# A change to a kernel

A Trainium2 kernel in raw Bass. Each change is traced through the code before it is run; then its result is given, and at the end why.

## The inputs

The reference program's inputs, by name, type and shape:

~~~text
x: float32 [3750, 256]
src: int32 [120000]
dst: int32 [120000]
edge_type_8: int32 [120000]
L0_gnn_conv_weights: float32 [8, 4, 256, 64]
L0_gnn_attn_l: float32 [8, 4, 64]
L0_gnn_attn_r: float32 [8, 4, 64]
L0_gnn_h_bias: float32 [256]
L0_mix_w_qkv: float32 [256, 1536]
L0_mix_w_out: float32 [512, 256]
L0_mix_b_out: float32 [256]
L0_ffn_attention_mask: float32 [8, 1, 1, 512]
L0_ffn_wr: float32 [256, 1]
L0_ffn_br: float32 [1]
L0_ffn_w1: float32 [256, 1024]
L0_ffn_b1: float32 [1024]
L0_ffn_w2: float32 [1024, 256]
L0_ffn_b2: float32 [256]
~~~

## The kernel

This version passes the check below. Parts that the changes do not touch are left out, as marked.

~~~python
import concourse.bass as bass
from concourse import mybir
from contextlib import ExitStack
NODES, DIM = 3750, 256
P = 128
NODE_TILES = -(-NODES // P)
NODES_PAD = NODE_TILES * P
RELS, HEADS, HEAD_DIM = 8, 4, 64
HEAD_COLS = HEAD_DIM + 1
ROW = HEADS * HEAD_COLS
EDGES = 120000
CHUNK_COLS = 15
SLOTS = 3
CHUNK_EDGES = P * CHUNK_COLS
CHUNKS = -(-EDGES // CHUNK_EDGES)
EDGES_PAD = CHUNKS * CHUNK_EDGES
CE = CHUNK_COLS * HEADS
MIX_HEADS, MIX_DIM = 8, 64
INNER = MIX_HEADS * MIX_DIM
HIDDEN = 4 * DIM
HID_TILES = HIDDEN // P
SELECTED = NODES // 2 - 1
GROUP_TILES = 3
GROUPS = NODE_TILES // GROUP_TILES
GROUP_TOKENS = GROUP_TILES * P
ITERS = CHUNKS // SLOTS
KV_ITERS = NODE_TILES // 2
MIX_ITERS = ITERS - KV_ITERS
MIX_TILES = NODE_TILES // MIX_ITERS
SEARCH_ROW = 336
SEARCH_ROWS = EDGES_PAD // SEARCH_ROW
PART_EDGES = EDGES_PAD // P
PIECE = 105
PIECES = PART_EDGES // PIECE
EPS = 1e-5
SLOPE = 0.2
BIG = 1e38
# ... lines 38 to 40 left out
def gps_layer(nc, a, out):
    f32, i32, bf16 = mybir.dt.float32, mybir.dt.int32, mybir.dt.bfloat16
    ALU, ACT, AX = mybir.AluOpType, mybir.ActivationFunctionType, mybir.AxisListType
    ds = bass.ds
    ctx = ExitStack()
    with ctx:
        def sb(name, shape, dt=f32, where=ctx):
            return where.enter_context(nc.sbuf_tensor(name, shape, dt))
        def sem(name):
            return ctx.enter_context(nc.semaphore(name))
        def dram(name, shape):
            return nc.dram_tensor(name, shape, f32, kind="Internal").ap()
# ... lines 53 to 68 left out
        ET = CHUNKS * CHUNK_COLS
# ... lines 70 to 80 left out
        psum = ctx.enter_context(nc.psum_tensor("psum", [P, 8, 512], f32))
        def tile_of(tensor, t):
            return tensor[:, ds(t, 1), :].rearrange("p o d -> p (o d)")
        def moments(dve, then, lo, hi, eps=EPS):
            b, t, u, m = bn[:, lo:hi], ln_t[:, lo:hi], ln_u[:, lo:hi], ln_mean[:, lo:hi]
            dve.tensor_tensor(t, b[:, :, 1], b[:, :, 4], ALU.subtract)
            dve.tensor_tensor(u, b[:, :, 2], b[:, :, 5], ALU.add)
            then(dve.tensor_tensor(m, b[:, :, 1], b[:, :, 4], ALU.add))
            dve.tensor_scalar(m, m, 0.5, None, ALU.mult)
            then(dve.tensor_tensor(t, t, t, ALU.mult))
            then(dve.tensor_scalar(u, u, 1.0 / DIM, eps, ALU.mult, ALU.add))
            then(dve.scalar_tensor_tensor(u, t, 0.25, u, ALU.mult, ALU.add))
        row_first_in, flat_in, edges_in, conv_in = (sem(n) for n in ("row_first_in", "flat_in", "edges_in", "conv_in"))
        attn_in = [sem("attn_l_in"), sem("attn_r_in")]
        x_in = [sem("x_in0"), sem("x_in1"), sem("x_in2")]
        const_ready, setup_done, std_ready = sem("const_ready"), sem("setup_done"), sem("std_ready")
        xn_ready, xt_psum, xt_ready = sem("xn_ready"), sem("xt_psum"), sem("xt_ready")
        logit_psum, logit_ready, logits_stored = sem("logit_psum"), sem("logit_ready"), sem("logits_stored")
        feat_psum, feat_ready = sem("feat_psum"), sem("feat_ready")
        store = [sem("store0"), sem("store1")]
        zeroed, rows_found = sem("zeroed"), [sem("rows_found0"), sem("rows_found1")]
        firsts_shifted, scattered, start_in = sem("firsts_shifted"), sem("scattered"), sem("start_in")
        piece_in, piece_done, piece_stored = [sem("piece_in0"), sem("piece_in1")], sem("piece_done"), [sem("piece_stored0"), sem("piece_stored1")]
        tile_seen, staged_seen = sem("tile_seen"), sem("staged_seen")
        HALF = NODE_TILES // 2
        LOGITS = RELS * HEADS
        LOGIT_TILES = 6
        X_PARTS = 3
        PART_TILES = NODE_TILES // X_PARTS
        marks = {}
        with ExitStack() as st:
# ... lines 112 to 116 left out
            xn = sb("xn", [P, LOGIT_TILES, DIM], f32, st)
            xt = sb("xt", [P, LOGIT_TILES, 2, P], f32, st)
            zeros = sb("zeros", [P, PART_EDGES // 3], f32, st)
            pieces = sb("pieces", [P, 3, PIECE * LOGITS], f32, st)
# ... lines 121 to 144 left out
            def _(dve):
                done = [0]
                def then(ins):
                    done[0] += 1
                    ins.then_inc(setup_done, 1)
                    dve.wait_ge(setup_done, done[0])
# ... lines 151 to 164 left out
                def search_rows(h):
                    ts = slice(h * HALF, (h + 1) * HALF)
                    then(dve.tensor_tensor(lower_row, row_first[:].unsqueeze(1).to_broadcast([P, HALF, SEARCH_ROWS]),
                                           node_id[:, ts].unsqueeze(2).to_broadcast([P, HALF, SEARCH_ROWS]), ALU.is_lt))
                    then(dve.tensor_reduce(row_of[:, ts], lower_row, AX.X, ALU.add))
                    then(dve.tensor_scalar(row_of[:, ts], row_of[:, ts], -1.0, 0.0, ALU.add, ALU.max))
                    then(dve.tensor_copy(row_idx[:, ts], row_of[:, ts]))
                    marks["rows %d" % h] = done[0]
# ... lines 173 to 217 left out
                then(dve.tensor_tensor(next_mask[:], dst, after, ALU.is_equal))
                def cols(tile):
                    return tile.rearrange("p (t c) -> p t c", c=CHUNK_COLS)
                for mask, open_, pass_, run, edge, far, order in (
                        (prev_mask, prev_open, prev_pass, first_run, 0, CHUNK_COLS - 1, 1),
# ... lines 223 to 239 left out
                for i in range(PIECES):
                    z = i % 2
                    piece = pieces[:, z].rearrange("p (e j) -> p e j", j=LOGITS)
                    picked = pieces[:, 2].rearrange("p (e j) -> p e j", j=LOGITS)
                    part = slice(i * PIECE, (i + 1) * PIECE)
                    dve.tensor_tensor(kind_is[:], kind_f[:, part].unsqueeze(2).to_broadcast([P, PIECE, RELS]),
                                      kind_no[:].unsqueeze(1).to_broadcast([P, PIECE, RELS]), ALU.is_equal)
                    dve.wait_ge(piece_in[z], 16 * (i // 2 + 1))
                    for j in range(LOGITS):
                        last = dve.tensor_tensor_scan(out=piece[:, :, j], data0=keep[:, part], data1=piece[:, :, j],
                                                      initial=carry[:, j:j + 1], op0=ALU.mult, op1=ALU.add)
                    then(last)
# ... lines 252 to 295 left out
            def _(pool):
                pool.memset(ident[:], 0.0).then_inc(const_ready, 1)
                for tile, pattern, step in ((iota_free, [[1, P]], 0), (block_base, [[P, NODE_TILES + 1]], 0),
                                            (node_id, [[P, NODE_TILES]], 1), (kind_no, [[1, RELS]], 0)):
                    pool.iota(tile[:], pattern=pattern, base=0, channel_multiplier=step,
                              allow_small_or_imprecise_dtypes=True).then_inc(const_ready, 1)
                pool.wait_ge(const_ready, 5)
                pool.affine_select(out=ident[:], in_=ident[:], compare_op=ALU.not_equal, fill=1.0, base=0,
                                   pattern=[[-1, P]], channel_multiplier=1).then_inc(const_ready, 2)
                def gather(out_, table_, idx, rows_, signal):
                    pool.indirect_dma_start(out=out_, out_offset=None, in_=table_,
                                            in_offset=bass.IndirectOffsetOnAxis(ap=idx, axis=0),
                                            bounds_check=rows_ - 1, oob_is_err=True).then_inc(signal, 16)
                for t in range(NODE_TILES):
                    if t % HALF == 0:
# ... lines 311 to 321 left out
            def _(act):
# ... lines 323 to 328 left out
                def norm(t, u):
                    act.wait_ge(xt_psum, t + 1)
                    nc.scalar.activation(xn[:, u], tile_of(x_res, t), ACT.Identity, bias=ln_shift[:, ds(t, 1)],
                                         scale=ln_rstd[:, ds(t, 1)]).then_inc(xn_ready, 1)
                def evacuate(n, u):
                    act.wait_ge(xt_psum, n + 1 + LOGIT_TILES)
                    nc.scalar.copy(xt[:, u], psum[:, u, 0:2 * P].rearrange("p (k n) -> p k n", k=2)).then_inc(xt_ready, 1)
                def logit_tiles(i, ahead=True):
                    for u in range(LOGIT_TILES):
                        evacuate(i * LOGIT_TILES + u, u)
                    for u in range(LOGIT_TILES if ahead else 0):
                        norm((i + 1) * LOGIT_TILES + u, u)
                    act.wait_ge(logit_psum, i + 1)
                    nc.scalar.copy(er_all[:, ds(i * LOGIT_TILES, LOGIT_TILES), :].rearrange("p t j -> p (t j)"),
                                   psum[:, 6, 0:LOGIT_TILES * LOGITS]).then_inc(logit_ready, 1)
                for u in range(LOGIT_TILES):
# ... lines 345 to 348 left out
                def norm2(t, u):
                    act.wait_ge(xt_psum, t + NODE_TILES + LOGIT_TILES - 1)
                    nc.scalar.activation(xn[:, u], tile_of(x_res, t), ACT.Identity, bias=ln_shift[:, ds(t, 1)],
                                         scale=ln_rstd[:, ds(t, 1)]).then_inc(xn_ready, 1)
                def tile(t, u, ahead):
                    if ahead:
                        norm2(t + 1, 1 - u)
                    act.wait_ge(store[u], (t // 2 if isinstance(t, int) else i_now[0]) * 16 + 16)
                    for r in range(RELS):
                        act.wait_ge(feat_psum, RELS * t + r + 1)
                        nc.scalar.copy(table[:, u, r], psum[:, 2 + r % 4, 0:ROW]).then_inc(feat_ready, 1)
                        if r == RELS // 2 and ahead:
                            evacuate(t + 1 + NODE_TILES, 1 - u)
                    act.wait_ge(feat_ready, RELS * t + RELS + 4)
                    act.dma_start(features.rearrange("(t n r) c -> t n (r c)", r=RELS, n=P)[ds(t, 1)].rearrange("o n c -> (o n) c"),
                                  table[:, u].rearrange("p r c -> p (r c)")).then_inc(store[u], 16)
# ... lines 365 to 367 left out
                with act.Fori(0, NODE_TILES // 2 - 1) as i:
                    i_now[0] = i
                    for u in range(2):
                        tile(i * 2 + u, u, True)
                tile(NODE_TILES - 2, 0, True)
                tile(NODE_TILES - 1, 1, False)
                for u in range(2):
                    act.wait_ge(store[u], 16 * (NODE_TILES // 2) + 16)
            @block.tensor
            def _(pe):
                pe.sem_inc(xt_psum, LOGIT_TILES)
                pe.wait_ge(const_ready, 7)
                pe.sem_inc(logit_ready, 1)
                def transposes(t, u):
                    pe.wait_ge(xn_ready, t + 1)
                    for k in range(2):
                        last = nc.tensor.transpose(psum[:, u, k * P:(k + 1) * P], xn[:, u, k * P:(k + 1) * P], ident[:])
                    last.then_inc(xt_psum, 1)
                pe.wait_ge(setup_done, marks["dst weights"])
                with pe.Fori(0, NODE_TILES // LOGIT_TILES) as i:
                    for u in range(LOGIT_TILES):
                        transposes(i * LOGIT_TILES + u, u)
                    pe.wait_ge(logit_ready, i + 1)
                    for u in range(LOGIT_TILES):
                        pe.wait_ge(xt_ready, i * LOGIT_TILES + u + 1)
                        for k in range(2):
                            last = nc.tensor.matmul(psum[:, 6, u * LOGITS:(u + 1) * LOGITS], xt[:, u, k], conv_er[:, k],
                                                    start=(k == 0), stop=(k == 1))
                    last.then_inc(logit_psum, 1)
                def tile(t, u, ahead):
                    pe.wait_ge(xt_ready, t + NODE_TILES + 1)
                    for r in range(RELS):
                        pe.wait_ge(feat_ready, RELS * t + r + 1)
                        for k in range(2):
                            last = nc.tensor.matmul(psum[:, 2 + r % 4, 0:ROW], xt[:, u, k],
                                                    conv[:, k, r * HEADS:(r + 1) * HEADS, :].rearrange("p h c -> p (h c)"),
                                                    start=(k == 0), stop=(k == 1))
                        last.then_inc(feat_psum, 1)
                        if r == RELS // 4 and ahead:
                            transposes(t + 1 + NODE_TILES, 1 - u)
                transposes(NODE_TILES, 0)
                pe.wait_ge(setup_done, marks["src weights"])
                with pe.Fori(0, NODE_TILES // 2 - 1) as i:
                    for u in range(2):
                        tile(i * 2 + u, u, True)
                tile(NODE_TILES - 2, 0, True)
                tile(NODE_TILES - 1, 1, False)
        PREP = 12
        gathered = [sem(f"gathered{u}") for u in range(SLOTS)]
        er_in = [sem(f"er_in{u}") for u in range(SLOTS)]
        idx_staged, chunk_free, chunk_done, prep, er_seen = (sem(n) for n in ("idx_staged", "chunk_free", "chunk_done", "prep", "er_seen"))
        decay_psum, masks_ready, masks_free, masks_psum, tails_psum, masks_copied, carries_psum, exp_ready = sem("decay_psum"), sem("masks_ready"), sem("masks_free"), sem("masks_psum"), sem("tails_psum"), sem("masks_copied"), sem("carries_psum"), sem("exp_ready")
        onehot_ready, sums_psum = sem("onehot_ready"), sem("sums_psum")
        first_step, extra_added = sem("first_step"), sem("extra_added")
        main_init, mixw_in, bias_in, centred = sem("main_init"), sem("mixw_in"), sem("bias_in"), sem("centred")
        xnb_ready, xtb_psum, xtb_ready, kv_psum = sem("xnb_ready"), sem("xtb_psum"), sem("xtb_ready"), sem("kv_psum")
        squares_ready, v_ready, var_ready, stdb_ready = sem("squares_ready"), sem("v_ready"), sem("var_ready"), sem("stdb_ready")
        rk_ready, k_ready, dots_psum, dots_added = sem("rk_ready"), sem("k_ready"), sem("dots_psum"), sem("dots_added")
        wq_psum, wq_ready, g_psum, g_ready, eff_psum, eff_ready = (sem(n) for n in ("wq_psum", "wq_ready", "g_psum", "g_ready", "eff_psum", "eff_ready"))
        dots_masked, mix_psum, mix_added = sem("dots_masked"), sem("mix_psum"), sem("mix_added")
        PAIRS = MIX_HEADS // 2
        TAILS, SMALL, SUMS, MORE, KEYS, VALUES = 0, 1, 2, 5, 6, 7
        with ExitStack() as st:
            rows = sb("rows", [P, SLOTS, CHUNK_COLS, ROW], f32, st)
            er = sb("er", [P, SLOTS, CHUNK_COLS, HEADS], f32, st)
            idx_now = sb("idx_now", [P, SLOTS, CHUNK_COLS], i32, st)
            onehot = sb("onehot", [P, SLOTS + 1, CHUNK_COLS, P], f32, st)
            e = sb("e", [P, CE], f32, st)
            lin = sb("lin", [P, CE], f32, st)
            mask_f = sb("mask_f", [P, SLOTS, CE], f32, st)
            mask_b = sb("mask_b", [P, SLOTS, CE], f32, st)
            max_f = sb("max_f", [P, CE], f32, st)
            max_b = sb("max_b", [P, CE], f32, st)
            seg_max = sb("seg_max", [P, CE], f32, st)
            reach_f = sb("reach_f", [P, CE], f32, st)
            reach_b = sb("reach_b", [P, CE], f32, st)
            pass_now = sb("pass_now", [P, SLOTS, 2, HEADS], f32, st)
            pass_t = sb("pass_t", [HEADS, 2 * P], f32, st)
            carry_f = sb("carry_f", [HEADS, SLOTS, P + 1], f32, st)
            carry_b = sb("carry_b", [HEADS, P + 1], f32, st)
            from_prev = sb("from_prev", [P, HEADS], f32, st)
            ones_row = sb("ones_row", [P, CE], f32, st)
            arg = sb("arg", [P, CE + HEADS], f32, st)
            ex = sb("ex", [P, CE + HEADS], f32, st)
            decay = sb("decay", [1, SLOTS, HEADS], f32, st)
            factor = sb("factor", [P, HEADS], f32, st)
            wqkv = sb("wqkv", [P, 2, 3 * INNER], f32, st)
            wout = sb("wout", [P, PAIRS, DIM], f32, st)
            bias = sb("bias", [1, 2, DIM], f32, st)
            bsum = sb("bsum", [1, DIM], f32, st)
            ones_b = sb("ones_b", [1, P], f32, st)
            hmean = sb("hmean", [P, 2, 2 * MIX_HEADS], f32, st)
            xn = sb("xnb", [P, 2, DIM], f32, st)
            xt = sb("xtb", [P, 2, 2, P], f32, st)
            kv_work = sb("kv_work", [P, 6, INNER], f32, st)
            squares, ks, vs = kv_work[:, 0:2], kv_work[:, 2:4], kv_work[:, 4:6]
            wqt = kv_work[:, 0:2].rearrange("p a n -> p (a n)").rearrange("p (a k n) -> p a k n", a=PAIRS, k=2)
            g = kv_work[:, 2:4].rearrange("p a n -> p (a n)").rearrange("p (a n) -> p a n", a=PAIRS)
# ... lines 466 to 472 left out
            def schedule(each):
                eng, body, between = each
                with eng.Fori(0, KV_ITERS) as i:
                    for u in range(SLOTS):
                        body(i * SLOTS + u, i, u, "kv", True)
                between()
                with eng.Fori(KV_ITERS, ITERS - 1) as i:
                    for u in range(SLOTS):
                        body(i * SLOTS + u, i, u, "mix", True)
                for u in range(SLOTS):
                    body((ITERS - 1) * SLOTS + u, ITERS - 1, u, "mix", u < SLOTS - 1)
            def mix_tiles(i, u):
                for j in range(2 * u, min(2 * u + 2, MIX_TILES)):
                    yield (i - KV_ITERS) * MIX_TILES + j, j % 2
            @block.sync
            def _(sp):
                sp.dma_start(wqkv[:], a["wqkv"].rearrange("(k p) n -> p k n", p=P)).then_inc(mixw_in, 16)
                sp.dma_start(wout[:], a["wout"].rearrange("(k p) n -> p k n", p=P)).then_inc(mixw_in, 16)
                sp.dma_start(bias[:, 0], a["h_bias"].rearrange("(o n) -> o n", o=1)).then_inc(bias_in, 16)
# ... lines 492 to 501 left out
            def _(pool):
                pool.sem_inc(chunk_free, SLOTS)
                with pool.Fori(0, ITERS) as i:
                    for u in range(SLOTS):
# ... lines 506 to 510 left out
                        for c in range(CHUNK_COLS):
                            pool.indirect_dma_start(out=rows[:, u, c], out_offset=None, in_=features,
                                                    in_offset=bass.IndirectOffsetOnAxis(ap=idx_now[:, u, c:c + 1], axis=0),
                                                    bounds_check=NODES_PAD * RELS - 1, oob_is_err=True).then_inc(gathered[u], 16)
            def hc(tile, n=CE):
                return tile[:, 0:n].rearrange("p (h c) -> p h c", h=HEADS)
            def by_head(edge_data, t):
                return edge_data[:, ds(t * CHUNK_COLS, CHUNK_COLS)].unsqueeze(1).to_broadcast([P, HEADS, CHUNK_COLS])
            @block.vector
            def _(dve):
# ... lines 521 to 532 left out
                dve.wait_ge(mixw_in, 32)
                wkv = [wqkv[:, k, INNER:3 * INNER].rearrange("p (h d) -> p h d", d=MIX_DIM) for k in range(2)]
                for k in range(2):
                    dve.tensor_reduce(hmean[:, k], wkv[k], AX.X, ALU.add).then_inc(centred, 1)
# ... lines 537 to 544 left out
                def after(t, n):
                    dve.wait_ge(prep, PREP * t + n)
# ... lines 547 to 560 left out
                def across(t, u):
                    dve.wait_ge(tails_psum, t + 1)
                    dve.tensor_tensor_scan(out=carry_f[:, u, 1:P + 1], data0=pass_t[:, 0:P], data1=psum[0:HEADS, TAILS, 0:P],
                                           initial=carry_f[:, u, 0:1], op0=ALU.add, op1=ALU.max)
                    dve.tensor_tensor_scan(out=carry_b[:, 0:P][:, ::-1], data0=pass_t[:, P:2 * P][:, ::-1],
                                           data1=psum[0:HEADS, TAILS, P:2 * P][:, ::-1],
                                           initial=-BIG, op0=ALU.add, op1=ALU.max).then_inc(prep, 1)
# ... lines 568 to 589 left out
                def blocks(t, u):
                    for j in range(0 if u == 0 else 2, 3):
                        first_of[u + j] = dve.value_load(last_block[P - 1:P, ds(t + j, 1)], min_val=0, max_val=NODE_TILES - 1)
                    return first_of[u], first_of[u + 1], first_of[u + 2]
                def one_hot(z, t, b):
                    dve.scalar_tensor_tensor(onehot[:, z], iota_free[:].unsqueeze(1).to_broadcast([P, CHUNK_COLS, P]),
                                             block_base[:, ds(b, 1)],
                                             dst_f[:, ds(t * CHUNK_COLS, CHUNK_COLS)].unsqueeze(2).to_broadcast([P, CHUNK_COLS, P]),
                                             ALU.add, ALU.is_equal).then_inc(onehot_ready, 1)
                def block_sums(b):
                    return acc[:, ds(b, 1)].rearrange("p o h c -> p (o h) c")
                def get_factor(t):
                    dve.wait_ge(first_step, 2 * t + 1)
                    dve.wait_ge(decay_psum, t + 1)
                    dve.tensor_scalar(factor[:], psum[:, SMALL, 16:16 + HEADS], 1.0, None, ALU.add).then_inc(first_step, 1)
                def add_first(t, u, b):
                    dve.wait_ge(sums_psum, t + b + 1)
                    dve.wait_ge(first_step, 2 * t + 2)
                    dve.wait_ge(extra_added, b + 1)
                    sums = block_sums(b)
                    for h in range(HEADS):
                        last = dve.scalar_tensor_tensor(sums[:, h, :], sums[:, h, :], factor[:, h:h + 1],
                                                        psum[:, SUMS + u, h * HEAD_COLS:(h + 1) * HEAD_COLS], ALU.mult, ALU.add)
                    last.then_inc(first_step, 1)
                def add_last(t, first, last):
                    with dve.If(first < last):
                        dve.wait_ge(sums_psum, t + last + 1)
                        dve.tensor_tensor(block_sums(last), block_sums(last),
                                          psum[:, MORE, 0:ROW].rearrange("p (h c) -> p h c", h=HEADS), ALU.add).then_inc(extra_added, 1)
                def kv_variance(k, z):
                    dve.wait_ge(squares_ready, 2 * k + 2)
                    dve.tensor_reduce(kv_var[:], squares.rearrange("p a (h d) -> p (a h) d", d=MIX_DIM), AX.X,
                                      ALU.add).then_inc(var_ready, 1)
                    dve.wait_ge(var_ready, 3 * k + 1)
                    dve.tensor_scalar(kv_var[:], kv_var[:], 1.0 / MIX_DIM, EPS, ALU.mult, ALU.add).then_inc(var_ready, 1)
                    dve.wait_ge(var_ready, 3 * k + 2)
                    dve.tensor_tensor(kv_prod[:], kv_var[:, 0:MIX_HEADS], kv_var[:, MIX_HEADS:], ALU.mult).then_inc(var_ready, 1)
                def kv_scale(k, z):
                    dve.wait_ge(stdb_ready, k + 1)
                    dve.reciprocal(rk[:], rk[:]).then_inc(rk_ready, 1)
                    dve.wait_ge(rk_ready, k + 1)
                    keys = ks[:, z].rearrange("p (h d) -> p h d", d=MIX_DIM)
                    dve.tensor_tensor(keys, keys, rk[:].unsqueeze(2).to_broadcast([P, MIX_HEADS, MIX_DIM]), ALU.mult).then_inc(k_ready, 1)
                def kv_add(n):
                    dve.wait_ge(dots_psum, n + 1)
                    flat_dots = dots[:].rearrange("p a b -> p (a b)")
                    dve.tensor_tensor(flat_dots, flat_dots, psum[:, TAILS, :], ALU.add).then_inc(dots_added, 1)
# ... lines 637 to 639 left out
                numerators(0, 0)
                def body(t, i, u, phase, more):
                    before, first, last = blocks(t, u)
                    k = i * 2 + u - 1
# ... lines 644 to 656 left out
                    if more:
                        one_hot((u + 1) % SLOTS, t + 1, last)
                        with dve.If(last < first + 2):
                            across(t + 1, (u + 1) % SLOTS)
                    if phase == "kv" and u:
                        kv_variance(k, u - 1)
                    if more:
# ... lines 664 to 667 left out
                    dve.sem_inc(chunk_done, 1)
                    if phase == "kv" and u:
                        kv_scale(k, u - 1)
                    if phase == "kv" and u != 1:
                        kv_add(i * 2 + u // 2)
                def between():
                    kv_add(NODE_TILES)
                    dve.wait_ge(dots_added, NODE_TILES + 2)
                    for lo in (0, MIX_DIM):
                        dve.tensor_scalar(dots_diag[lo:lo + MIX_DIM, :, lo:lo + MIX_DIM], dots[lo:lo + MIX_DIM, :, lo:lo + MIX_DIM],
                                          1.0 / NODES, None, ALU.mult).then_inc(dots_masked, 1)
                    dve.wait_ge(g_psum, 1)
                    dve.tensor_copy(g.rearrange("p a b -> p (a b)").rearrange("p (a b) -> p a b", a=2), psum[:, KEYS:KEYS + 2, :]).then_inc(g_ready, 1)
                    dve.wait_ge(eff_psum, 1)
                    dve.tensor_copy(eff[:].rearrange("p a b -> p (a b)"), psum[:, TAILS, :]).then_inc(eff_ready, 1)
                def mixed_body(t, i, u, phase, more):
                    body(t, i, u, phase, more)
                    if phase == "mix":
                        pair = list(mix_tiles(i, u))
                        dve.wait_ge(mix_psum, pair[-1][0] + 1)
                        for n, z in pair:
                            dve.tensor_tensor(tile_of(x_res, n), tile_of(x_res, n), psum[:, VALUES, z * DIM:(z + 1) * DIM],
                                              ALU.add).then_inc(mix_added, 1)
                schedule((dve, mixed_body, between))
                add_last(CHUNKS - 1, first_of[SLOTS], first_of[SLOTS + 1])
            @block.scalar
            def _(act):
                def norm(n, t, z):
                    act.wait_ge(xtb_psum, n + 1)
                    nc.scalar.activation(xn[:, z], tile_of(x_res, t), ACT.Identity, bias=ln_shift[:, ds(t, 1)],
                                         scale=ln_rstd[:, ds(t, 1)]).then_inc(xnb_ready, 1)
                def evacuate(n, through, z, bank, at):
                    act.wait_ge(xtb_psum, through + 2)
                    nc.scalar.copy(xt[:, z], psum[:, bank, at:at + 2 * P].rearrange("p (k n) -> p k n", k=2)).then_inc(xtb_ready, 1)
                def masks(t, u):
                    nc.scalar.copy(hc(mask_f[:, u]), by_head(prev_mask, t))
                    nc.scalar.copy(hc(mask_b[:, u]), by_head(next_mask, t))
                    nc.scalar.copy(pass_now[:, u, 0], prev_pass[:, ds(t, 1)].to_broadcast([P, HEADS]))
                    nc.scalar.copy(pass_now[:, u, 1], next_pass[:, ds(t, 1)].to_broadcast([P, HEADS])).then_inc(masks_ready, 1)
                def open_masks(t):
                    act.wait_ge(masks_psum, t + 1)
                    nc.scalar.copy(pass_t[:], psum[0:HEADS, TAILS, 2 * P:4 * P]).then_inc(masks_copied, 1)
                def exponentials(t, u):
                    act.wait_ge(prep, PREP * t + 2)
                    act.sem_inc(masks_free, 1)
                    nc.scalar.copy(rows[:, u, :, HEAD_DIM::HEAD_COLS], ones_row[:].rearrange("p (c h) -> p c h", h=HEADS))
                    act.wait_ge(prep, PREP * t + 10)
                    nc.scalar.activation(ex[:], arg[:], ACT.Exp).then_inc(exp_ready, 1)
                act.wait_ge(main_init, 8)
                masks(0, 0)
                open_masks(0)
                masks(1, 1)
                exponentials(0, 0)
                def body(t, i, u, phase, more):
                    k = i * 2 + u
                    ahead = more and (u < SLOTS - 2 or not isinstance(t, int))
                    pair = [(n + NODE_TILES, n, z) for n, z in mix_tiles(i, u)] if phase == "mix" else []
                    if phase == "kv" and u < 2:
                        norm(k, k, u)
                    for n, tile, z in pair:
                        norm(n, tile, z)
                    if more:
                        open_masks(t + 1)
                    if phase == "kv" and u < 2:
                        evacuate(k, k + 1, u, VALUES, 0)
                    for n, tile, z in pair:
                        evacuate(n, pair[-1][0] + 1, z, KEYS, z * DIM)
                    if more:
                        exponentials(t + 1, (u + 1) % SLOTS)
                    if ahead:
                        masks(t + 2, (u + 2) % SLOTS)
                    if phase == "kv" and u:
                        act.wait_ge(var_ready, 3 * (k - 1) + 3)
                        nc.scalar.activation(rk[:], kv_prod[:], ACT.Sqrt).then_inc(stdb_ready, 1)
                    if phase == "kv" and u < 2:
                        act.wait_ge(kv_psum, k + 1)
                        for j in range(2):
                            nc.scalar.activation(squares[:, j], psum[:, KEYS + j, :], ACT.Square).then_inc(squares_ready, 1)
                        nc.scalar.copy(ks[:, u], psum[:, KEYS, :])
                        nc.scalar.copy(vs[:, u], psum[:, VALUES, :]).then_inc(v_ready, 1)
                def between():
                    act.wait_ge(wq_psum, 1)
                    nc.scalar.copy(wqt.rearrange("p a k n -> p (a k n)").rearrange("p (b n) -> p b n", b=2),
                                   psum[:, KEYS:KEYS + 2, :]).then_inc(wq_ready, 1)
                schedule((act, body, between))
            @block.tensor
            def _(pe):
                pe.sem_inc(xtb_psum, 2)
                pe.sem_inc(mix_added, 1)
                pe.sem_inc(chunk_done, 1)
                pe.sem_inc(v_ready, 1)
                pe.sem_inc(k_ready, 1)
                pe.wait_ge(main_init, 8)
                def mask_tails(t, u):
                    pe.wait_ge(masks_ready, t + 1)
                    for j in range(2):
                        last = nc.tensor.matmul(psum[0:HEADS, TAILS, (2 + j) * P:(3 + j) * P], pass_now[:, u, j], ident[:], start=True, stop=True)
                    last.then_inc(masks_psum, 1)
                def tails(t):
                    pe.wait_ge(prep, PREP * t + 4)
                    pe.wait_ge(masks_copied, t + 1)
                    for j, tile in enumerate((hc(max_f)[:, :, CHUNK_COLS - 1], hc(max_b)[:, :, 0])):
                        last = nc.tensor.matmul(psum[0:HEADS, TAILS, j * P:(j + 1) * P], tile, ident[:], start=True, stop=True)
                    last.then_inc(tails_psum, 1)
                def carries(t, u):
                    pe.wait_ge(prep, PREP * t + 6)
                    nc.tensor.matmul(psum[:, SMALL, 0:HEADS], carry_f[:, u, 0:P], ident[0:HEADS, 0:HEADS], start=True, stop=True)
                    nc.tensor.matmul(psum[:, SMALL, HEADS:2 * HEADS], carry_b[:, 1:P + 1], ident[0:HEADS, 0:HEADS],
                                     start=True, stop=True).then_inc(carries_psum, 1)
                def products(n, z):
                    pe.wait_ge(v_ready, n + 1)
                    pe.wait_ge(k_ready, n + 1)
                    for j in range(PAIRS):
                        last = nc.tensor.matmul(psum[:, TAILS, j * P:(j + 1) * P], vs[:, z, j * P:(j + 1) * P],
                                                ks[:, z, j * P:(j + 1) * P], start=True, stop=True)
                    last.then_inc(dots_psum, 1)
                def step(t, u, b, z, bank, between=lambda c: None):
                    pe.wait_ge(onehot_ready, t + b + 1)
                    if z < SLOTS:
                        pe.wait_ge(prep, PREP * t + PREP)
                    for c in range(CHUNK_COLS):
                        last = nc.tensor.matmul(psum[:, bank, 0:ROW], onehot[:, z, c], rows[:, u, c],
                                                start=(c == 0), stop=(c == CHUNK_COLS - 1))
                        between(c)
                    last.then_inc(sums_psum, 1)
                first_of = {}
                mask_tails(0, 0)
                tails(0)
                carries(0, 0)
                pe.wait_ge(centred, 6)
                def transposes(n, z, bank, at):
                    pe.wait_ge(xnb_ready, n + 1)
                    for j in range(2):
                        last = nc.tensor.transpose(psum[:, bank, at + j * P:at + (j + 1) * P], xn[:, z, j * P:(j + 1) * P], ident[:])
                    last.then_inc(xtb_psum, 1)
                def body(t, i, u, phase, more):
                    if u == 0:
                        first_of[0] = pe.value_load(last_block[P - 1:P, ds(t + 1, 1)], min_val=0, max_val=NODE_TILES - 1)
                    first_of[u + 1] = pe.value_load(last_block[P - 1:P, ds(t + 2, 1)], min_val=0, max_val=NODE_TILES - 1)
                    first, last_b = first_of[u], first_of[u + 1]
                    k = i * 2 + u
                    pair = list(mix_tiles(i, u)) if phase == "mix" else []
                    def mix():
                        if pair:
                            pe.wait_ge(mix_added, pair[0][0] + 1)
                        for n, z in pair:
                            pe.wait_ge(xtb_ready, n + NODE_TILES + 1)
                            nc.tensor.matmul(psum[:, VALUES, z * DIM:(z + 1) * DIM], ones_b[:], bsum[:], start=True, stop=False)
                            for half in range(2):
                                last = nc.tensor.matmul(psum[:, VALUES, z * DIM:(z + 1) * DIM], xt[:, z, half], eff[:, half],
                                                        start=False, stop=(half == 1))
                            last.then_inc(mix_psum, 1)
                    def between_products(c):
                        if c == 7:
                            pe.wait_ge(chunk_done, t + 1)
                            nc.tensor.matmul(psum[:, SMALL, 16:16 + HEADS], onehot[0:1, u, 0, :], decay[:, u],
                                             start=True, stop=True).then_inc(decay_psum, 1)
                        if more and c == 0:
                            if phase == "kv" and u != 2:
                                pe.wait_ge(dots_added, i * 2 + u + 1)
                            mask_tails(t + 1, (u + 1) % SLOTS)
                        if more and c == 3:
                            tails(t + 1)
                        if c == 5 and phase == "kv" and u < 2:
                            transposes(k, u, VALUES, 0)
                        if c == 5:
                            for n, z in pair:
                                transposes(n + NODE_TILES, z, KEYS, z * DIM)
                        if more and c == 8:
                            carries(t + 1, (u + 1) % SLOTS)
                        if c == CHUNK_COLS - 4 and phase == "kv" and u != 1:
                            products(i * 2 + u // 2, 1 - u // 2)
                        if c == CHUNK_COLS - 2:
                            mix()
                    step(t, u, first, u, SUMS + u, between_products)
                    with pe.If(first < last_b):
                        with pe.Fori(first + 1, last_b + 1) as b:
                            step(t, u, b, SLOTS, MORE)
                    pe.wait_ge(sums_psum, t + last_b + 1)
                    pe.sem_inc(chunk_free, 1)
                    if phase == "kv" and u < 2:
                        pe.wait_ge(xtb_ready, k + 1)
                        for j in range(2):
                            for half in range(2):
                                last = nc.tensor.matmul(psum[:, KEYS + j, :], xt[:, u, half], wqkv[:, half, (1 + j) * INNER:(2 + j) * INNER],
                                                        start=(half == 0), stop=(half == 1))
                        last.then_inc(kv_psum, 1)
                def between():
                    pe.wait_ge(dots_added, NODE_TILES + 1)
                    products(NODE_TILES, 1)
                    for j in range(PAIRS):
                        for half in range(2):
                            n = (2 * j + half) * P
                            last = nc.tensor.transpose(psum[:, KEYS + n // 512, n % 512:n % 512 + P], wqkv[:, half, j * P:(j + 1) * P], ident[:])
                    last.then_inc(wq_psum, 1)
                    pe.wait_ge(dots_masked, 2)
                    pe.wait_ge(wq_ready, 1)
                    for j in range(PAIRS):
                        n = j * DIM
                        last = nc.tensor.matmul(psum[:, KEYS + n // 512, n % 512:n % 512 + DIM], dots_diag[:, j], wout[:, j], start=True, stop=True)
                    last.then_inc(g_psum, 1)
                    pe.wait_ge(g_ready, 1)
                    for half in range(2):
                        for j in range(PAIRS):
                            last = nc.tensor.matmul(psum[:, TAILS, half * DIM:(half + 1) * DIM], wqt[:, j, half], g[:, j],
                                                    start=(j == 0), stop=(j == PAIRS - 1))
                    last.then_inc(eff_psum, 1)
                    pe.wait_ge(eff_ready, 1)
                schedule((pe, body, between))
        tail_step, ln2_std, wts_in, small_in = sem("tail_step"), sem("ln2_std"), sem("wts_in"), sem("small_in")
        wt_psum, wt_ready, w_stored, w_row_in = sem("wt_psum"), sem("wt_ready"), sem("w_stored"), sem("w_row_in")
        xf_staged, xf_psum, xf_ready = sem("xf_staged"), sem("xf_psum"), sem("xf_ready")
        h_psum, h_ready, y_psum, y_ready, ones_ready = (sem(n) for n in ("h_psum", "h_ready", "y_psum", "y_ready", "ones_ready"))
        out_ready, out_stored = sem("out_ready"), sem("out_stored")
        LN_PARTS = ((0, GROUP_TILES), (GROUP_TILES, 3 * GROUP_TILES), (3 * GROUP_TILES, NODE_TILES))
        OUT_TILES = 5
        with ExitStack() as st:
            w1 = sb("w1", [P, 2, HIDDEN], f32, st)
            w2 = sb("w2", [P, HID_TILES, DIM], f32, st)
            b1 = sb("b1", [P, HID_TILES], f32, st)
            wr = sb("wr", [P, DIM], f32, st)
            br = sb("br", [P, 1], f32, st)
            b2 = sb("b2", [1, DIM], f32, st)
# ... lines 891 to 910 left out
            def _(dve):
                done = [0]
                def then(ins):
                    done[0] += 1
                    ins.then_inc(tail_step, 1)
                    dve.wait_ge(tail_step, done[0])
                x_heads = flat_x.rearrange("p (t d) -> p t d", d=HEAD_DIM)
                then(dve.tensor_scalar(rden[:], heads[:, :, HEAD_DIM], 1e-30, None, ALU.max))
                then(dve.reciprocal(rden[:], rden[:]))
                for part, (lo, hi) in enumerate(LN_PARTS):
                    hs = slice(lo * HEADS, hi * HEADS)
                    then(dve.tensor_tensor(heads[:, hs, 0:HEAD_DIM], heads[:, hs, 0:HEAD_DIM],
# ... lines 923 to 930 left out
                    moments(dve, then, lo, hi)
                    marks["variance %d" % part] = done[0]
                    dve.wait_ge(ln2_std, part + 1)
                    then(dve.reciprocal(ln_rstd[:, lo:hi], ln_rstd[:, lo:hi]))
                    with dve.Fori(lo // GROUP_TILES, hi // GROUP_TILES) as i:
# ... lines 936 to 939 left out
                    done[0] += hi - lo
                    marks["xn %d" % part] = done[0]
                    dve.wait_ge(tail_step, done[0])
                dve.wait_ge(small_in, 64)
# ... lines 944 to 996 left out
            def _(pool):
                pool.memset(ones[:], 1.0).then_inc(ones_ready, 1)
                pool.memset(lower[:], 1.0).then_inc(ones_ready, 1)
                pool.wait_ge(ones_ready, 2)
                pool.affine_select(out=lower[:], in_=lower[:], compare_op=ALU.is_gt, fill=0.0, base=0,
                                   pattern=[[-1, P]], channel_multiplier=1).then_inc(ones_ready, 1)
            @block.scalar
            def _(act):
                def root(part):
                    lo, hi = LN_PARTS[part]
                    act.wait_ge(tail_step, marks["variance %d" % part])
                    nc.scalar.activation(ln_rstd[:, lo:hi], ln_u[:, lo:hi], ACT.Sqrt).then_inc(ln2_std, 1)
                def stage(g):
                    for j in range(GROUP_TILES):
                        act.wait_ge(xf_psum, GROUP_TILES * g + j + 1)
                        nc.scalar.copy(xf[:, j], tile_of(xn2, g * GROUP_TILES + j)).then_inc(xf_staged, 1)
                def evacuate(g):
                    for j in range(GROUP_TILES):
                        act.wait_ge(xf_psum, GROUP_TILES * g + j + 1 + GROUP_TILES)
                        nc.scalar.copy(xft[:, :, j * P:(j + 1) * P], psum[:, j % 2, 0:2 * P].rearrange("p (k n) -> p k n", k=2)).then_inc(xf_ready, 1)
                def group(g, more=True, part=None):
                    for c in range(HID_TILES):
                        if c == HID_TILES // 2 and part is not None:
                            root(part)
                            act.wait_ge(tail_step, marks["xn %d" % part])
                        if c == HID_TILES // 2 and more:
                            stage(g + 1)
                        act.wait_ge(h_psum, HID_TILES * g + c + 1)
# ... lines 1025 to 1028 left out
                    for j in range(GROUP_TILES):
                        act.wait_ge(y_psum, GROUP_TILES * g + j + 1)
                        nc.scalar.copy(tile_of(y_all, g * GROUP_TILES + j), psum[:, 4 + j % 2, 0:DIM]).then_inc(y_ready, 1)
                root(0)
                act.wait_ge(tail_step, marks["xn 0"])
                stage(0)
                evacuate(0)
                act.wait_ge(small_in, 64)
                group(0, part=1)
                group(1)
                group(2, part=2)
                act.wait_ge(wt_psum, 1)
                nc.scalar.copy(weight_t[:], psum[0:NODE_TILES, 7, 0:P]).then_inc(wt_ready, 1)
                with act.Fori(3, GROUPS - 1) as g:
                    group(g)
                group(GROUPS - 1, False)
            @block.tensor
            def _(pe):
                pe.sem_inc(xf_psum, GROUP_TILES)
                def transposes(g):
                    for j in range(GROUP_TILES):
                        pe.wait_ge(xf_staged, GROUP_TILES * g + j + 1)
                        if j == 2:
                            pe.wait_ge(xf_ready, GROUP_TILES * g + 1)
                        for k in range(2):
                            last = nc.tensor.transpose(psum[:, j % 2, k * P:(k + 1) * P], xf[:, j, k * P:(k + 1) * P], ident[:])
                        last.then_inc(xf_psum, 1)
                def group(g, more=True):
                    pe.wait_ge(xf_ready, GROUP_TILES * g + GROUP_TILES)
                    for c in range(HID_TILES):
                        if c >= 2:
                            pe.wait_ge(h_ready, HID_TILES * g + c - 1)
                        for k in range(2):
                            last = nc.tensor.matmul(psum[:, 2 + c % 2, 0:GROUP_TOKENS], w1[:, k, c * P:(c + 1) * P], xft[:, k],
                                                    start=(k == 0), stop=(k == 1))
                        last.then_inc(h_psum, 1)
# ... lines 1065 to 1067 left out
                    for j in range(GROUP_TILES):
                        if j == 2:
                            pe.wait_ge(y_ready, GROUP_TILES * g + 1)
                        nc.tensor.matmul(psum[:, 4 + j % 2, 0:DIM], ones[:], b2[:], start=True, stop=False)
                        for c in range(HID_TILES):
                            last = nc.tensor.matmul(psum[:, 4 + j % 2, 0:DIM], hid[:, c, j * P:(j + 1) * P], w2[:, c],
                                                    start=False, stop=(c == HID_TILES - 1))
                        last.then_inc(y_psum, 1)
# ... lines 1076 to 1081 left out
                pe.wait_ge(tail_step, marks["weight"])
                nc.tensor.matmul(psum[0:NODE_TILES, 7, 0:P], weight[:], ident[:], start=True, stop=True).then_inc(wt_psum, 1)
                with pe.Fori(3, GROUPS - 1) as g:
                    group(g)
                group(GROUPS - 1, False)
def kernel(x, src, dst, edge_type_8, L0_gnn_conv_weights, L0_gnn_attn_l, L0_gnn_attn_r, L0_gnn_h_bias,
# ... lines 1088 to 1092 left out
    def chunks(values, fill):
        padded = np.full(EDGES_PAD, fill, values.dtype)
        padded[:EDGES] = values
        return padded
    def lay(padded):
        return padded.reshape(CHUNKS, P, CHUNK_COLS).transpose(1, 0, 2).reshape(P, -1)
    src, dst, kind = (np.asarray(v) for v in (src, dst, edge_type_8))
    dst_pad = chunks(dst, NODES_PAD - 1)
    before = np.concatenate([np.full(1, -1, dst.dtype), dst_pad[:-1]])
    after = np.concatenate([dst_pad[1:], np.full(1, -1, dst.dtype)])
# ... lines 1103 to 1105 left out
    arrays = {
# ... lines 1107 to 1113 left out
        "h_bias": np.asarray(L0_gnn_h_bias), "b_out": np.asarray(L0_mix_b_out),
        "wqkv": np.asarray(L0_mix_w_qkv), "wout": np.asarray(L0_mix_w_out),
        "wr": np.asarray(L0_ffn_wr).reshape(DIM), "br": np.asarray(L0_ffn_br),
        "w1": np.asarray(L0_ffn_w1), "w2": np.asarray(L0_ffn_w2),
# ... lines 1118 to 1121 left out
    aps = {k[3:]: nc.dram_tensor(k, v.shape, mybir.dt.from_np(v.dtype), kind="ExternalInput").ap() for k, v in arrays.items()}
    out = nc.dram_tensor("out", (NODES, DIM), mybir.dt.float32, kind="ExternalOutput").ap()
# ... lines 1124 to 1127 left out
~~~

## The check

Each version is built for the chip and then run in the instruction-level simulator with its race detector on. The run must end, and the outputs must be finite and agree with the reference within bounds. A version can fail by a data race, a semaphore race, a deadlock, NaN or inf, wrong values, a read of memory that it has not written, or a refusal by the build. The simulator fills memory that was never written with NaN and refuses most reads of bytes that still belong to an earlier tile.

## Change 1, to the kernel above

~~~diff
--- before.py
+++ after.py
@@ -420,7 +420,7 @@
         onehot_ready, sums_psum = sem("onehot_ready"), sem("sums_psum")
         first_step, extra_added = sem("first_step"), sem("extra_added")
         main_init, mixw_in, bias_in, centred = sem("main_init"), sem("mixw_in"), sem("bias_in"), sem("centred")
-        xnb_ready, xtb_psum, xtb_ready, kv_psum = sem("xnb_ready"), sem("xtb_psum"), sem("xtb_ready"), sem("kv_psum")
+        xnb_ready, xtb_psum, xtb_ready, keys_psum, values_psum = sem("xnb_ready"), sem("xtb_psum"), sem("xtb_ready"), sem("keys_psum"), sem("values_psum")
         squares_ready, v_ready, var_ready, stdb_ready = sem("squares_ready"), sem("v_ready"), sem("var_ready"), sem("stdb_ready")
         rk_ready, k_ready, dots_psum, dots_added = sem("rk_ready"), sem("k_ready"), sem("dots_psum"), sem("dots_added")
         wq_psum, wq_ready, g_psum, g_ready, eff_psum, eff_ready = (sem(n) for n in ("wq_psum", "wq_ready", "g_psum", "g_ready", "eff_psum", "eff_ready"))
@@ -730,6 +730,11 @@
                         open_masks(t + 1)
                     if phase == "kv" and u < 2:
                         evacuate(k, k + 1, u, VALUES, 0)
+                        act.wait_ge(keys_psum, k + 1)
+                        nc.scalar.copy(ks[:, u], psum[:, KEYS, :])
+                    if phase == "kv" and u:
+                        for j, tile in enumerate((ks, vs)):
+                            nc.scalar.activation(squares[:, j], tile[:, u - 1], ACT.Square).then_inc(squares_ready, 1)
                     for n, tile, z in pair:
                         evacuate(n, pair[-1][0] + 1, z, KEYS, z * DIM)
                     if more:
@@ -740,10 +745,7 @@
                         act.wait_ge(var_ready, 3 * (k - 1) + 3)
                         nc.scalar.activation(rk[:], kv_prod[:], ACT.Sqrt).then_inc(stdb_ready, 1)
                     if phase == "kv" and u < 2:
-                        act.wait_ge(kv_psum, k + 1)
-                        for j in range(2):
-                            nc.scalar.activation(squares[:, j], psum[:, KEYS + j, :], ACT.Square).then_inc(squares_ready, 1)
-                        nc.scalar.copy(ks[:, u], psum[:, KEYS, :])
+                        act.wait_ge(values_psum, k + 1)
                         nc.scalar.copy(vs[:, u], psum[:, VALUES, :]).then_inc(v_ready, 1)
                 def between():
                     act.wait_ge(wq_psum, 1)
@@ -817,6 +819,11 @@
                                 last = nc.tensor.matmul(psum[:, VALUES, z * DIM:(z + 1) * DIM], xt[:, z, half], eff[:, half],
                                                         start=False, stop=(half == 1))
                             last.then_inc(mix_psum, 1)
+                    def project(z, part, bank, signal):
+                        for half in range(2):
+                            last = nc.tensor.matmul(psum[:, bank, :], xt[:, z, half], wqkv[:, half, part * INNER:(part + 1) * INNER],
+                                                    start=(half == 0), stop=(half == 1))
+                        last.then_inc(signal, 1)
                     def between_products(c):
                         if c == 7:
                             pe.wait_ge(chunk_done, t + 1)
@@ -828,8 +835,11 @@
                             mask_tails(t + 1, (u + 1) % SLOTS)
                         if more and c == 3:
                             tails(t + 1)
-                        if c == 5 and phase == "kv" and u < 2:
+                        if c == 0 and phase == "kv" and u < 2:
                             transposes(k, u, VALUES, 0)
+                        if c == 2 and phase == "kv" and u < 2:
+                            pe.wait_ge(xtb_ready, k + 1)
+                            project(u, 1, KEYS, keys_psum)
                         if c == 5:
                             for n, z in pair:
                                 transposes(n + NODE_TILES, z, KEYS, z * DIM)
@@ -846,12 +856,7 @@
                     pe.wait_ge(sums_psum, t + last_b + 1)
                     pe.sem_inc(chunk_free, 1)
                     if phase == "kv" and u < 2:
-                        pe.wait_ge(xtb_ready, k + 1)
-                        for j in range(2):
-                            for half in range(2):
-                                last = nc.tensor.matmul(psum[:, KEYS + j, :], xt[:, u, half], wqkv[:, half, (1 + j) * INNER:(2 + j) * INNER],
-                                                        start=(half == 0), stop=(half == 1))
-                        last.then_inc(kv_psum, 1)
+                        project(u, 2, VALUES, values_psum)
                 def between():
                     pe.wait_ge(dots_added, NODE_TILES + 1)
                     products(NODE_TILES, 1)
~~~

### Trace

1. Hunks, in order.
- Semaphores: `kv_psum` becomes `keys_psum` and `values_psum`.
- ACT body, early part: after `evacuate`, a wait on `keys_psum` and the copy of KEYS to `ks[:, u]`. For u = 1, 2, two `Square` activations read `ks[:, u-1]` and `vs[:, u-1]` in SBUF and write `squares`.
- ACT body, end: the squares from PSUM and the `ks` copy go; `vs[:, u]` is copied after `values_psum`.
- PE: a helper `project(z, part, bank, signal)`.
- PE in `between_products`: kv transposes move from c == 5 to c == 0, and KEYS is projected at c == 2.
- PE body end: VALUES is projected, without its own `xtb_ready` wait.

2. Operands. `part` 1 gives `wqkv` columns 512:1024 and part 2 gives 1024:1536, as `(1 + j) * INNER` did for j = 0, 1. The output is 512 fp32, one bank. `Square` from SBUF to SBUF is legal on ScalarE. Values used to go to bank KEYS+1 = 7 = VALUES, so the banks are unchanged. `project` is defined before its closure is called.

3. Can PE and ACT block each other? At k = 0, u = 0: `xtb_psum` starts at 2, `norm(0)` needs 1. PE at c == 0 needs `dots_added` 1, then runs `mask_tails(1)` and transposes 0. ACT does `open_masks(1)`, then evacuate needs `xtb_psum` 3, which transposes 0 supply. PE at c == 2 needs `xtb_ready` 1 from evacuate, and ACT then needs `keys_psum` 1. `tails` at c == 3 needs `masks_copied`, already issued on ACT. For u = 1 PE needs `dots_added` 2i+2, supplied by `kv_add(2i)` at the end of DVE body u = 0, whose products ran at c == 11 of PE body u = 0. The printed chain has no cycle.

4. Are KEYS and VALUES overwritten too early? Transposes k write VALUES after `xnb_ready` k+1. `norm(k)` follows the `vs` copy of tile k-1 on ACT, a strict FIFO, and its increment fires at completion. KEYS for tile k is written after `xtb_ready` k+1, whose evacuate follows the earlier `ks` copy. The VALUES projection at the body end overwrites the transposed data, but the same PE body waited for `xtb_ready` k+1 at c == 2. The KEYS+VALUES split therefore holds.

5. Are the SBUF slots free? `ks[:, 0]` of tile 2i replaces tile 2i-2, read by `products(2i-1)` in the u = 2 body before; `keys_psum` is incremented later on PE. `ks[:, 1]` of tile 2i+1 replaces tile 2i-1, read by `products(2i)` at u = 0, c == 11, before the u = 1 projection. `xt[:, u]` is still needed by the values projection; its next writer waits for transposes k+2, later on PE. `squares` is rewritten at u = 1 after ACT's earlier `var_ready` wait of 3(k-1)+3, behind the DVE reduce.

6. Does the DVE scale `ks` before ACT squares it? `kv_variance(k, u-1)` waits `squares_ready` 2k+2 with its own k = 2i+u-1. Two increments per tile still occur, at u = 1 for tile 2i and u = 2 for tile 2i+1. `kv_scale` comes after the variance and root, so keys are squared unscaled.

7. New kind of access: ACT now reads what ACT wrote. Formerly the squares read PSUM written by PE. The Trainium skill's VectorE page says the drain does not make a same-engine read-after-write safe and reports a stale ScalarE accumulator output too; the same page says a semaphore is needed. So a wait covering each write has to be found.

8. u = 1, tile 2i, slot 0. `vs[:, 0]` is written at the end of body u = 0. In body u = 1, `norm(2i+1)` is issued after it and increments `xnb_ready`; PE waits for that, transposes, and increments `xtb_psum`; ACT's evacuate waits `through + 2`. That round trip covers both `vs[:, 0]` and `ks[:, 0]`. Closed.

9. u = 2, tile 2i+1, slot 1. `phase == "kv" and u < 2` is false, so there is no norm, evacuate or `keys_psum` wait. After `copy(vs[:, 1], ...).then_inc(v_ready, 1)` ACT executes only `open_masks(t + 1)` and then the squares. Does `masks_psum` t+2 cover the copy? With i = 0, t = 2: ACT waits `masks_psum` 4, from PE `mask_tails(3)`. That waits `masks_ready` 4, incremented by `masks(3, 0)`, issued in ACT body t = 1 as `masks(t + 2, ...)`, before the `vs[:, 1]` copy. It covers `ks[:, 1]`, copied earlier in that body, but not `vs[:, 1]`.

10. Could another PE wait before `mask_tails(3)` bring it in? At u = 2 the `dots_added` wait is skipped (`u != 2`). PE passes `onehot_ready` and `prep` 36, for chunk 2's preparation. In the printed lines the one-hot of chunk 2 and `kv_scale` of tile 0 belong to DVE body t = 1; neither waits on tile 1's `v_ready`. `v_ready` starts at 1, so tile 1 brings it to 3; the only waiter on 3 is `products(2, 1)` in the next u = 0 body. `products(1, 0)`, at c == 11 of this body, needs only 2 and is after c == 0 anyway. Parts of DVE `body` and `numerators` are left out, but the printed `v_ready` waits are all in PE `products`.

11. Hence `Square` of `vs[:, 1]` reads bytes whose last write, the immediately preceding tile's copy on the same engine, no wait orders. The `pass_t` copy and the `ks` square lie between, which spaces them in time without supplying a wait. It repeats in every kv iteration, i = 0 to 14; the middle trip t = 23 has the same structure.

12. Elsewhere: `between` still finds `products(NODE_TILES, 1)` with `v_ready` 31 and `k_ready` 31, and `wqt` over `squares` follows the last `var_ready` wait. Mix transposes remain at c == 5 in KEYS.

13. Weighing: no deadlock, bank or count fault appears. The unordered read-after-write on `vs[:, 1]` at u = 2 is present on every schedule and would be met first at t = 2. The forecast is a data race reported on `kv_work`; the remaining doubt is whether the detector accepts same-engine order on ACT.

Verdict before the run: it fails with a data race (chance of passing: 14 in 100).

### Result

The version failed with a data race.

~~~text
RaceCondition: Single-core race (core 0)
READ(kv_work) without proper synchronization with prior op WRITE(kv_work) which is Activation instruction #432, but this READ is only synchronized with Activation instructions through #430.
Prior Instruction I-3991 : ACT TensorCopy wait:S[values_psum]>=R[Activation_tmp_3927] out=[dt.float32@kv_work_set+2560:[[3072, 128], [1, 512]]] in=[dt.float32@psum_set+3584:[[4096, 128], [1, 512]]]  update:S[v_ready]++1
Current Instruction I-3997 : ACT Activation out=[dt.float32@kv_work_set+512:[[3072, 128], [1, 512]]] in=[dt.float32@kv_work_set+2560:[[3072, 128], [1, 512]], 0, 1, 0] func=ActivationFunctionType.Square  update:S[squares_ready]++1
~~~

## Trying a fix

Steps 9 to 11 found it: I-3997 is the `Square` reading `kv_work` offset 2560, `vs[:, 1]`, and I-3991 is its copy, #432, beyond the covered #430. ACT must wait for `v_ready` at `k + 1`, the copy's own increment, before either square.

~~~diff
--- before.py
+++ after.py
@@ -734,4 +734,5 @@
                         nc.scalar.copy(ks[:, u], psum[:, KEYS, :])
                     if phase == "kv" and u:
+                        act.wait_ge(v_ready, k + 1)
                         for j, tile in enumerate((ks, vs)):
                             nc.scalar.activation(squares[:, j], tile[:, u - 1], ACT.Square).then_inc(squares_ready, 1)
~~~

`v_ready` starts at 1 and tile k-1 raises it to `k + 1`, so the wait covers `vs[:, u - 1]` and the `ks` copy issued before it. The next increment comes later on ACT, so the wait races with none, and it needs no other engine beyond the initial PE increment. The remaining risk is a second fault hidden by the first, in the moved transposes or in left-out lines; the printed slot and bank reuse looks ordered. Chance of passing: 88 in 100.

The patched version passed the check.

The pass confirms that the wait closes the reported race; it was not run on a chip. It cures the fault by ordering the read after the copy's completion, and keeps the whole change. "ACT must wait ... before either square" is too strong: at u = 2 the `ks` copy was already covered (step 9), and at u = 1 both were (step 8). The wait could stand between the two squares.

## Why change 1 failed

The deciding rule, from the message, is that the order of one engine's queue does not synchronize a write with a later read. In the passing kernel the squares read PSUM after `act.wait_ge(kv_psum, k + 1)`. The Trainium skill's VectorE page reports stale same-engine reads on trn2, but says one intervening DVE op removed them. Here two ACT ops intervene, so harm on a chip is unclear.

The trace in hindsight. The forecast of the trace was right. Steps 9 to 11 decided it and hold. Step 7 overstates in "the same page says a semaphore is needed": that page lists a semaphore, one intervening DVE op or strict ordering as each removing the stale read, and ascribes the need for a semaphore to AWS's compiler. Step 10 rested partly on left-out DVE lines, as it said; the message confirms that they supplied no order. The result settles the doubt in step 13: the detector does not accept ACT queue order as synchronization. The patched version's pass shows no second fault behind the race, as steps 3 to 6 expected.

To carry over. When a change makes an engine read a buffer which that same engine wrote, find for each unrolled body a wait that covers the write's completion; a body that skips the usual round trip may have none.
